# A change to a kernel

A Trainium2 kernel in raw Bass. Each change is traced through the code before it is run; then its result is given, and at the end why.

## The inputs

From the reference program:

~~~python
kernel_name = 'mk_adj_preln_d1_adj_r2_bb32ed'
_drawn_inputs = setup_inputs
def setup_inputs(seed: int=0):
    np.random.seed(seed)
    _w = jnp.asarray
    def _rec_inputs():
        import jax
        import jax.numpy as jnp
        _gk = jax.random.key(seed)
        x = -8.776e-05 + 1 * jax.random.normal(jax.random.fold_in(_gk, 1), (10000, 128), jnp.float32)
        _a = jax.random.bernoulli(jax.random.fold_in(_gk, 2), 0.0016, (10000, 10000))
        _a = jnp.logical_or(_a, jnp.eye(10000, dtype=bool))
        _af = _a.astype(jnp.float32)
        _af = _af * jax.random.uniform(jax.random.fold_in(_gk, 3), (10000, 10000), jnp.float32, 0.05, 1)
        adj = _af
        return (x, adj)
    x, adj = _rec_inputs()
    def _L0_gnn_setup():
        import jax, jax.numpy as jnp
        import numpy as np
        N_USER = 10000
        N_ITEM = 10000
        HID = 128
        key = jax.random.key(seed)
        k1, k2, k3, k4, k5, k6, k7 = jax.random.split(key, 7)
        scale = 1.0 / np.sqrt(HID)
        return {'user_feat': jax.random.normal(k1, (N_USER, HID), dtype=jnp.float32), 'item_feat': jax.random.normal(k2, (N_ITEM, HID), dtype=jnp.float32), 'adj': jax.random.uniform(k3, (N_USER, N_ITEM), dtype=jnp.float32), 'W_item': jax.random.uniform(k4, (HID, HID), dtype=jnp.float32, minval=-scale, maxval=scale), 'b_item': jax.random.uniform(k5, (HID,), dtype=jnp.float32, minval=-scale, maxval=scale), 'W_user': jax.random.uniform(k6, (HID, HID), dtype=jnp.float32, minval=-scale, maxval=scale), 'b_user': jax.random.uniform(k7, (HID,), dtype=jnp.float32, minval=-scale, maxval=scale)}
    _L0_gnn_all = _L0_gnn_setup()
    _L0_gnn_in = {k: v for k, v in _L0_gnn_all.items() if k in ('item_feat', 'W_item', 'b_item', 'W_user', 'b_user')}
    del _L0_gnn_all
    return {'x': x, 'adj': adj, 'L0_gnn_item_feat': _L0_gnn_in['item_feat'], 'L0_gnn_W_item': _L0_gnn_in['W_item'], 'L0_gnn_b_item': _L0_gnn_in['b_item'], 'L0_gnn_W_user': _L0_gnn_in['W_user'], 'L0_gnn_b_user': _L0_gnn_in['b_user']}
def setup_inputs(seed=0):
    import zlib
    import numpy as np
    out = dict(_drawn_inputs(seed))
    spreads = {}
    factors = {}
    for name, (base, spread) in spreads.items():
        noise = np.random.default_rng([zlib.crc32(name.encode()), seed]).standard_normal(out[name].shape)
        drawn = base * np.exp(spread * noise) if base else spread * noise
        out[name] = jnp.asarray(drawn.astype(out[name].dtype))
    for name, factor in factors.items():
        out[name] = (out[name] * factor).astype(out[name].dtype)
    return out
~~~

## The kernel

This version passes the check below.

~~~python
from contextlib import ExitStack
import concourse.bass as bass
from concourse import mybir
P = 128
N_USER = 10000
N_ITEM = 10000
HID = 128
EPS = 1e-5
ACC_BANKS = 4
BANK_PITCH = 512
SLOT_W = ACC_BANKS * BANK_PITCH
BANK_W = 512
GROUP_W = ACC_BANKS * BANK_W
GROUPS = -(-N_USER // GROUP_W)
LAST_BANK_W = N_USER - (GROUPS * ACC_BANKS - 1) * BANK_W
BLOCK = 32
SLICES = HID // BLOCK
UNIT_BLOCKS = BANK_W // BLOCK
GROUP_BLOCKS = GROUP_W // BLOCK
WARM_BLOCKS = P // BLOCK
RING_GAP = 96
CHUNKS = N_ITEM // P
REM = N_ITEM - CHUNKS * P
A_SLOTS = 8
S_SLOTS = 4
PAIR = 2
ROWS_BLOCK = 64
REM_ROWS = 3 * REM + 2
REM_HI = 2 * REM
DMA_SCRATCH = 8192
REM_AFTER = 30
TRIO = 3
TRIOS = CHUNKS // TRIO
TRIO_W = TRIO * P
H_BANKS = 2
LEAD = 2
ITEM_SLOTS = 2
PIECE_TRIOS = 2
PIECES = TRIOS // PIECE_TRIOS
PIECE_W = PIECE_TRIOS * TRIO_W
PIECE_TILES = PIECE_TRIOS * TRIO
UNITS = ACC_BANKS
BODY = 12
H_REM_AT = 28
BU_AT = 24
WU_AT = 4
FREE = 1
QUARTERED = 2
HALVED = 10
ROWS_AT = 14
SMALL_AFTER = 18
PARTS = ACC_BANKS - 1
WARM_FIRST = 5
WARM_THEN = 4
assert 0 < LAST_BANK_W <= BANK_W <= BANK_PITCH and BANK_W % BLOCK == 0 and SLICES * BLOCK == P
assert CHUNKS % TRIO == 0 and PIECES * PIECE_TRIOS == TRIOS
assert REM_ROWS <= ROWS_BLOCK and PAIR * ROWS_BLOCK <= P and ACC_BANKS % PAIR == 0
F32 = mybir.dt.float32
F32R = mybir.dt.float32r
ALU = mybir.AluOpType
ACT = mybir.ActivationFunctionType
AX_X = mybir.AxisListType.X
SUM_EVERY = 2
NORM_EVERY = 5
REM_EVERY = 4
FIRST = {"sum": 22, "mean": 30, "centre": 32, "square": 35, "sum_squares": 36, "wide_every": 4, "var": 51, "eps": 54, "sqrt": 57,
         "root": 58, "norm": 59, "user": 61, "rem_round": 50, "rem_subtract": 52, "rem": 66}
LATER = {"sum": 6, "mean": 15, "centre": 18, "square": 21, "sum_squares": 22, "wide_every": 5, "var": 40, "eps": 43, "sqrt": 46,
         "root": 47, "norm": 50, "turned": 53, "turned_lo": 54, "user": 57, "rem_round": 38, "rem_subtract": 40, "rem": 66}
X_AT = 14
AHEAD = 2
def unit_at(c, at, every):
    k, rest = divmod(c - at, every)
    return k if rest == 0 and 0 <= k < UNITS else None
def at_of(g, step):
    return (FIRST if g == 0 else LATER)[step]
def bank_w(g, k):
    return LAST_BANK_W if g == GROUPS - 1 and k == ACC_BANKS - 1 else BANK_W
def blocks(g, k):
    return slice(k * UNIT_BLOCKS, k * UNIT_BLOCKS + -(-bank_w(g, k) // BLOCK))
def parts_of(g, c):
    if g > 0 or c >= QUARTERED + HALVED:
        return 1
    return ACC_BANKS if c < QUARTERED else ACC_BANKS // 2
def parts_before(c):
    return sum(parts_of(0, i) - 1 for i in range(c))
def group_w(g):
    return sum(bank_w(g, k) for k in range(ACC_BANKS))
def graph_layer(nc, adj_tiles, adj_rem, item_t, x_slices, x_t, mean_of, w_item_and_bias, w_user_t, b_user, out_t):
    with ExitStack() as ctx:
        def sb(name, shape, dt=F32):
            return ctx.enter_context(nc.sbuf_tensor(name, shape, dt))
        def sem(name):
            return ctx.enter_context(nc.semaphore(name))
        wi_bi = sb("wi_bi", [P, 2, HID])
        wi, bi = wi_bi[:, 0, :], wi_bi[:, 1, :]
        wu_at = nc.sbuf_base
        wu = sb("wu", [P, HID])
        wu_lo = nc.alloc_sbuf_tensor_at("wu_lo", [P, HID], F32R, offset=wu_at)
        wu_hi = sb("wu_hi", [P, HID], F32R)
        sb("gap", [P, RING_GAP])
        hi_ring = sb("hi_ring", [P, S_SLOTS, SLOT_W], F32R)
        h_hi = sb("h_hi", [P, CHUNKS, HID], F32R)
        h_lo = sb("h_lo", [P, CHUNKS, HID], F32R)
        ring_at = nc.sbuf_base
        a_ring = sb("a_ring", [P, A_SLOTS, SLOT_W])
        lo_ring = nc.alloc_sbuf_tensor_at("lo_ring", [P, A_SLOTS, SLOT_W], F32R, offset=ring_at)
        a_rem = sb("a_rem", [P, PAIR, BANK_W])
        rem_parts = sb("rem_parts", [P, PAIR, BANK_W], F32R)
        h_rem = sb("h_rem", [P, HID], F32R)
        bu = sb("bu", [1, HID])
        bu_hi = sb("bu_hi", [1, HID], F32R)
        bu_lo = sb("bu_lo", [1, HID], F32R)
        items_at = nc.sbuf_base
        items = sb("items", [P, ITEM_SLOTS, PIECE_W])
        turned_hi = nc.alloc_sbuf_tensor_at("turned_hi", [P, 2, BANK_W], F32R, offset=items_at)
        turned_lo = nc.alloc_sbuf_tensor_at("turned_lo", [P, BANK_W], F32R, offset=items_at + 2 * BANK_W * 4)
        items_rem = sb("items_rem", [P, REM])
        h_full = sb("h_full", [P, H_BANKS, TRIO, HID])
        h_full_rem_at = nc.sbuf_base
        h_full_rem = sb("h_full_rem", [REM, HID])
        h_rem_lo = nc.alloc_sbuf_tensor_at("h_rem_lo", [REM, HID], F32R, offset=h_full_rem_at)
        spread = sb("spread", [P, P])
        y = sb("y", [P, ACC_BANKS, BANK_W])
        rows = sb("rows", [P, GROUP_BLOCKS, BLOCK])
        normed_t = sb("normed_t", [P, UNIT_BLOCKS, BLOCK])
        squares = normed_t
        stat = sb("stat", [P, 5, GROUP_BLOCKS])
        sums, var, std, inv, root = (stat[:, i, :] for i in range(5))
        banks = [[ctx.enter_context(nc.psum_tensor(f"acc{half}{k}", [P, 512], F32)) for k in range(ACC_BANKS)] for half in range(2)]
        h_banks, h_rem_bank, warm_bank = banks[1][2:4], banks[1][1], banks[1][0]
        def acc_of(g):
            return banks[g % 2]
        def columns_of(blocks_tile):
            return blocks_tile[:, :, :].rearrange("p b i -> p (b i)")
        def means_of(g):
            return banks[(g + 1) % 2][0][:, 0:GROUP_BLOCKS]
        def variances_of(g):
            return banks[(g + 1) % 2][0][:, GROUP_BLOCKS:2 * GROUP_BLOCKS]
        w_item_loaded = sem("w_item_loaded")
        user_loaded = sem("user_loaded")
        item_loaded = [sem(f"item_loaded{i}") for i in range(ITEM_SLOTS)]
        item_first_loaded = sem("item_first_loaded")
        item_rem_loaded = sem("item_rem_loaded")
        a_loaded = [sem(f"a_loaded{s}") for s in range(A_SLOTS)]
        part_hi = sem("part_hi")
        part_lo = sem("part_lo")
        rem_loaded = sem("rem_loaded")
        rem_moved = sem("rem_moved")
        rem_hi_set = sem("rem_hi_set")
        rem_lo_set = sem("rem_lo_set")
        h_rem_lo_set = sem("h_rem_lo_set")
        bu_hi_set = sem("bu_hi_set")
        bu_lo_set = sem("bu_lo_set")
        wu_hi_set = sem("wu_hi_set")
        wu_lo_set = sem("wu_lo_set")
        turned_hi_set = sem("turned_hi_set")
        turned_lo_set = sem("turned_lo_set")
        rows_loaded = [sem(f"rows_loaded{k}") for k in range(UNITS)]
        warm_set = sem("warm_set")
        spread_loaded = sem("spread_loaded")
        h_first_done = sem("h_first_done")
        h_first_summed = sem("h_first_summed")
        h_first_hi_set = sem("h_first_hi_set")
        h_first_lo_set = sem("h_first_lo_set")
        h_done = sem("h_done")
        h_summed = sem("h_summed")
        h_hi_set = sem("h_hi_set")
        h_lo_set = sem("h_lo_set")
        h_rem_done = sem("h_rem_done")
        h_rem_summed = sem("h_rem_summed")
        rem_set = sem("rem_set")
        hi_written = sem("hi_written")
        lo_written = sem("lo_written")
        chunk_used = [sem(f"chunk_used{s}") for s in range(S_SLOTS)]
        acc_done = sem("acc_done")
        y_ready = [sem(f"y_ready{k}") for k in range(ACC_BANKS)]
        stored = sem("stored")
        last_stored = sem("last_stored")
        rem_used = sem("rem_used")
        chain = sem("chain")
        summed = sem("summed")
        mean_ready = sem("mean_ready")
        centred_ready = sem("centred_ready")
        squares_ready = sem("squares_ready")
        squares_summed = sem("squares_summed")
        variance_done = sem("variance_done")
        var_ready = sem("var_ready")
        std_ready = sem("std_ready")
        root_ready = sem("root_ready")
        normed_ready = sem("normed_ready")
        normed_t_ready = sem("normed_t_ready")
        user_done = sem("user_done")
        x_loaded = sem("x_loaded")
        block = ctx.enter_context(nc.Block())
        @block.sync
        def _(sp):
            def load_piece(piece):
                slot = piece % ITEM_SLOTS
                if piece >= ITEM_SLOTS:
                    sp.wait_ge(h_done, PIECE_TRIOS * (piece - ITEM_SLOTS + 1))
                sp.dma_start(items[:, slot, :], item_t[:, piece * PIECE_W:(piece + 1) * PIECE_W]).then_inc(item_loaded[slot], 16)
            def load_tile(g, c):
                n = g * CHUNKS + c
                s, old = n % A_SLOTS, n - A_SLOTS
                if old >= 0:
                    sp.wait_ge(chunk_used[old % S_SLOTS], old // S_SLOTS + 1)
                sp.dma_start(a_ring[:, s, 0:group_w(g)], adj_tiles[n, :, 0:group_w(g)]).then_inc(a_loaded[s], 16)
            def load_rem(g):
                if g > 0:
                    sp.wait_ge(rem_lo_set, PAIR * g)
                for k in range(ACC_BANKS):
                    row, n = k % PAIR * ROWS_BLOCK, BANK_W
                    sp.dma_start(a_rem[row:row + REM_ROWS, k // PAIR, 0:n], adj_rem[g * ACC_BANKS + k, :, 0:n]).then_inc(rem_loaded, 16)
            def load_small():
                sp.dma_start(items_rem[:, :], item_t[:, CHUNKS * P:N_ITEM]).then_inc(item_rem_loaded, 16)
                sp.dma_start(wu[:, :], w_user_t).then_inc(user_loaded, 16)
                sp.dma_start(spread[:, :], mean_of).then_inc(spread_loaded, 16)
                sp.dma_start(bu[:, :], b_user).then_inc(user_loaded, 16)
            def store(k):
                sp.wait_ge(y_ready[k], GROUPS)
                sp.dma_start(out_t[GROUPS - 1, :, k, 0:bank_w(GROUPS - 1, k)], y[:, k, 0:bank_w(GROUPS - 1, k)]).then_inc(last_stored, 16)
            sp.dma_start(items[:, 0, 0:TRIO_W], item_t[:, 0:TRIO_W]).then_inc(item_first_loaded, 16)
            load_tile(0, 0)
            sp.dma_start(items[:, 0, TRIO_W:PIECE_W], item_t[:, TRIO_W:PIECE_W]).then_inc(item_loaded[0], 16)
            load_tile(0, 1)
            load_tile(0, 2)
            load_piece(1)
            for c in range(3, A_SLOTS):
                if c == PIECE_TILES:
                    load_piece(2)
                load_tile(0, c)
            for g in range(GROUPS):
                for c in range(CHUNKS):
                    if g == 0 and c == SMALL_AFTER:
                        load_small()
                    if c == REM_AFTER:
                        load_rem(g)
                    if g == 0 and c % PIECE_TILES == 0 and 2 <= c // PIECE_TILES < PIECES - 1:
                        load_piece(c // PIECE_TILES + 1)
                    if g > 0 or c >= A_SLOTS:
                        load_tile(g, c)
            for k in range(ACC_BANKS):
                store(k)
            sp.wait_ge(last_stored, 16 * ACC_BANKS)
        @block.gpsimd
        def _(pool):
            nc.gpsimd.memset(normed_t[:, 0:WARM_BLOCKS, :], 1.0).then_inc(warm_set, 1)
            def load_rows(g, k):
                pool.dma_start(rows[:, blocks(g, k), :], x_slices[g, :, blocks(g, k), :]).then_inc(rows_loaded[k], 16)
            def load_x(g, k):
                pool.dma_start(y[:, k, 0:bank_w(g, k)], x_t[g, :, k, 0:bank_w(g, k)]).then_inc(x_loaded, 16)
            def move_rem_weights():
                pool.wait_ge(h_rem_lo_set, 1)
                pool.wait_ge(bu_hi_set, 1)
                pool.wait_ge(bu_lo_set, 1)
                for part in range(PAIR):
                    row = part * ROWS_BLOCK
                    pool.dma_start(h_rem[row + REM:row + 2 * REM, :], h_rem_lo[:, :]).then_inc(rem_moved, 16)
                    pool.dma_start(h_rem[row + 3 * REM:row + 3 * REM + 1, :], bu_hi[:, :]).then_inc(rem_moved, 16)
                    pool.dma_start(h_rem[row + 3 * REM + 1:row + 3 * REM + 2, :], bu_lo[:, :]).then_inc(rem_moved, 16)
            for g in range(GROUPS):
                if g > 0:
                    for k in range(ACC_BANKS):
                        pool.wait_ge(y_ready[k], g)
                        pool.dma_start(out_t[g - 1, :, k, :], y[:, k, :]).then_inc(stored, 16)
                    pool.wait_ge(stored, g * (16 * ACC_BANKS))
                if g == 0:
                    for k in range(UNITS):
                        pool.wait_ge(hi_written, ROWS_AT + SUM_EVERY * k)
                        load_rows(0, k)
                for k in range(UNITS):
                    pool.wait_ge(hi_written, g * CHUNKS + X_AT + k * BODY)
                    load_x(g, k)
                    if (g, k) == (0, 1):
                        move_rem_weights()
                if g + 1 < GROUPS:
                    for k in range(UNITS):
                        pool.wait_ge(normed_t_ready, g * UNITS + k + 1)
                        load_rows(g + 1, k)
        @block.scalar
        def _(act):
            act.dma_start(wi_bi[:, :, :], w_item_and_bias).then_inc(w_item_loaded, 16)
            def tile_there(g, c):
                n = g * CHUNKS + c
                act.wait_ge(a_loaded[n % A_SLOTS], (n // A_SLOTS + 1) * 16)
            def slot_free(g, c):
                n = g * CHUNKS + c
                if n >= S_SLOTS:
                    act.wait_ge(chunk_used[n % S_SLOTS], n // S_SLOTS)
            def round_hi(g, c):
                n, cols = g * CHUNKS + c, slice(0, group_w(g))
                tile_there(g, c)
                slot_free(g, c)
                nc.scalar.copy(hi_ring[:, n % S_SLOTS, cols], a_ring[:, n % A_SLOTS, cols]).then_inc(hi_written, 1)
            def round_part(c, part, parts):
                s, r, w = c % A_SLOTS, c % S_SLOTS, GROUP_W // parts
                if part == 0:
                    tile_there(0, c)
                    slot_free(0, c)
                cols = slice(part * w, (part + 1) * w)
                nc.scalar.copy(hi_ring[:, r, cols], a_ring[:, s, cols]).then_inc(part_hi if part < parts - 1 else hi_written, 1)
            def h_first_round_hi():
                act.wait_ge(h_first_summed, 1)
                nc.scalar.copy(h_hi[:, 0, :], h_full[:, 0, 0, :]).then_inc(h_first_hi_set, 1)
            def h_round_hi(trio):
                if trio == 0:
                    act.wait_ge(h_summed, 1)
                    nc.scalar.copy(h_hi[:, 1:TRIO, :], h_full[:, 0, 1:TRIO, :]).then_inc(h_hi_set, 1)
                    return
                act.wait_ge(h_summed, trio + 1)
                nc.scalar.copy(h_hi[:, trio * TRIO:(trio + 1) * TRIO, :], h_full[:, trio % H_BANKS, :, :]).then_inc(h_hi_set, 1)
            def h_rem_round():
                act.wait_ge(h_rem_summed, 1)
                for part in range(PAIR):
                    for at in (0, REM_HI):
                        row = part * ROWS_BLOCK + at
                        nc.scalar.copy(h_rem[row:row + REM, :], h_full_rem[:, :]).then_inc(rem_set, 1)
            def bu_round():
                act.wait_ge(user_loaded, 2 * 16)
                nc.scalar.copy(bu_hi[:, :], bu[:, :]).then_inc(bu_hi_set, 1)
            def wu_round():
                nc.scalar.copy(wu_hi[:, :], wu[:, :]).then_inc(wu_hi_set, 1)
            def left_over_round(g, part):
                if part == 0:
                    act.wait_ge(rem_loaded, (g + 1) * (16 * ACC_BANKS))
                    if g > 0:
                        act.wait_ge(rem_used, g)
                rows_p = slice(part * ROWS_BLOCK, part * ROWS_BLOCK + REM_ROWS)
                nc.scalar.copy(rem_parts[rows_p, :, :], a_rem[rows_p, :, :]).then_inc(rem_hi_set, 1)
            def turned_round(g, k):
                u, v, n = g * UNITS + k, (g - 1) * UNITS + k, bank_w(g, k)
                act.wait_ge(normed_t_ready, u + 1)
                if v >= 2:
                    act.wait_ge(user_done, u - 1)
                nc.scalar.copy(turned_hi[:, v % 2, 0:n], columns_of(normed_t)[:, 0:n]).then_inc(turned_hi_set, 1)
            def square(g, k):
                u, b = g * UNITS + k, blocks(g, k)
                n = b.stop - b.start
                act.wait_ge(centred_ready, u + 1)
                if k > 0:
                    act.wait_ge(squares_summed, u)
                elif g == 1:
                    act.wait_ge(user_done, u)
                elif g > 1:
                    act.wait_ge(turned_lo_set, u - UNITS)
                nc.scalar.activation(squares[:, 0:n, :], rows[:, b, :], ACT.Square).then_inc(squares_ready, 1)
            def root_of_var(g):
                act.wait_ge(var_ready, g + 1)
                nc.scalar.activation(std, var, ACT.Sqrt).then_inc(std_ready, 1)
            for g in range(GROUPS):
                for c in range(CHUNKS):
                    parts = parts_of(g, c)
                    if parts > 1:
                        for part in range(parts):
                            if c == 0 and part == 0:
                                h_first_round_hi()
                            if c == 0 and part == 2:
                                h_round_hi(0)
                            round_part(c, part, parts)
                    else:
                        round_hi(g, c)
                    if g == 0 and c in (1, 4):
                        h_round_hi(1 if c == 1 else 2)
                    if g == 0 and c % TRIO == 0 and c >= 2 * TRIO and c // TRIO + 1 < TRIOS:
                        h_round_hi(c // TRIO + 1)
                    if g == 0 and c == BU_AT:
                        bu_round()
                    if g == 0 and c == H_REM_AT + 4:
                        h_rem_round()
                    if g == 1 and c == WU_AT:
                        wu_round()
                    if c - at_of(g, "rem_round") in (0, REM_EVERY):
                        left_over_round(g, (c - at_of(g, "rem_round")) // REM_EVERY)
                    k = unit_at(c, at_of(g, "square"), at_of(g, "wide_every"))
                    if k is not None:
                        square(g, k)
                    if c == at_of(g, "sqrt"):
                        root_of_var(g)
                    k = unit_at(c, at_of(g, "turned"), NORM_EVERY) if g > 0 else None
                    if k is not None:
                        turned_round(g, k)
        @block.vector
        def _(dve):
            def subtract_lo(g, c):
                n, cols = g * CHUNKS + c, slice(0, group_w(g))
                s, r = n % A_SLOTS, n % S_SLOTS
                dve.wait_ge(hi_written, n + 1)
                nc.vector.tensor_tensor(lo_ring[:, s, cols], a_ring[:, s, cols], hi_ring[:, r, cols], ALU.subtract).then_inc(lo_written, 1)
            def subtract_part(c, part, parts):
                s, r, w = c % A_SLOTS, c % S_SLOTS, GROUP_W // parts
                if part < parts - 1:
                    dve.wait_ge(part_hi, parts_before(c) + part + 1)
                else:
                    dve.wait_ge(hi_written, c + 1)
                cols = slice(part * w, (part + 1) * w)
                nc.vector.tensor_tensor(lo_ring[:, s, cols], a_ring[:, s, cols], hi_ring[:, r, cols],
                                        ALU.subtract).then_inc(part_lo if part < parts - 1 else lo_written, 1)
            def h_first_add_bias():
                dve.wait_ge(h_first_done, 1)
                nc.vector.tensor_tensor(h_full[:, 0, 0, :], h_rem_bank[:, 0:HID], bi, ALU.add).then_inc(h_first_summed, 1)
            def h_first_subtract_lo():
                dve.wait_ge(h_first_hi_set, 1)
                nc.vector.tensor_tensor(h_lo[:, 0, :], h_full[:, 0, 0, :], h_hi[:, 0, :], ALU.subtract).then_inc(h_first_lo_set, 1)
            def h_add_bias(trio):
                dve.wait_ge(h_done, trio + 1)
                if trio == 0:
                    nc.vector.tensor_tensor(h_full[:, 0, 1:TRIO, :], h_banks[0][:, HID:TRIO_W].rearrange("p (c d) -> p c d", d=HID),
                                            bi.unsqueeze(1).broadcast_to([P, TRIO - 1, HID]), ALU.add).then_inc(h_summed, 1)
                    return
                nc.vector.tensor_tensor(h_full[:, trio % H_BANKS, :, :],
                                        h_banks[trio % H_BANKS][:, 0:TRIO_W].rearrange("p (c d) -> p c d", d=HID),
                                        bi.unsqueeze(1).broadcast_to([P, TRIO, HID]), ALU.add).then_inc(h_summed, 1)
            def h_subtract_lo(trio):
                dve.wait_ge(h_hi_set, trio + 1)
                if trio == 0:
                    nc.vector.tensor_tensor(h_lo[:, 1:TRIO, :], h_full[:, 0, 1:TRIO, :], h_hi[:, 1:TRIO, :],
                                            ALU.subtract).then_inc(h_lo_set, 1)
                    return
                nc.vector.tensor_tensor(h_lo[:, trio * TRIO:(trio + 1) * TRIO, :], h_full[:, trio % H_BANKS, :, :],
                                        h_hi[:, trio * TRIO:(trio + 1) * TRIO, :], ALU.subtract).then_inc(h_lo_set, 1)
            def h_rem_add_bias():
                dve.wait_ge(h_rem_done, 1)
                nc.vector.tensor_tensor(h_full_rem[:, :], h_rem_bank[0:REM, 0:HID], bi[0:REM, :], ALU.add).then_inc(h_rem_summed, 1)
            def h_rem_subtract_lo():
                dve.wait_ge(rem_set, 2 * PAIR)
                nc.vector.tensor_tensor(h_rem_lo[:, :], h_full_rem[:, :], h_rem[0:REM, :], ALU.subtract).then_inc(h_rem_lo_set, 1)
            def bu_subtract_lo():
                dve.wait_ge(bu_hi_set, 1)
                nc.vector.tensor_tensor(bu_lo[:, :], bu[:, :], bu_hi[:, :], ALU.subtract).then_inc(bu_lo_set, 1)
            def wu_subtract_lo():
                dve.wait_ge(wu_hi_set, 1)
                dve.wait_ge(user_done, UNITS)
                nc.vector.tensor_tensor(wu_lo[:, :], wu[:, :], wu_hi[:, :], ALU.subtract).then_inc(wu_lo_set, 1)
            def left_over_subtract(g, part):
                rows_p = slice(part * ROWS_BLOCK + REM_HI, part * ROWS_BLOCK + REM_HI + REM)
                dve.wait_ge(rem_hi_set, g * PAIR + part + 1)
                nc.vector.tensor_tensor(rem_parts[rows_p, :, :], a_rem[rows_p, :, :], rem_parts[rows_p, :, :],
                                        ALU.subtract).then_inc(rem_lo_set, 1)
            def turned_subtract(g, k):
                u, v, n = g * UNITS + k, (g - 1) * UNITS + k, bank_w(g, k)
                dve.wait_ge(turned_hi_set, v + 1)
                if v > 0:
                    dve.wait_ge(user_done, u)
                nc.vector.tensor_tensor(turned_lo[:, 0:n], columns_of(normed_t)[:, 0:n], turned_hi[:, v % 2, 0:n],
                                        ALU.subtract).then_inc(turned_lo_set, 1)
            def sum_rows(g, k):
                b = blocks(g, k)
                dve.wait_ge(rows_loaded[k], 16 * (g + 1))
                nc.vector.reduce_sum(sums[:, b], rows[:, b, :], AX_X).then_inc(summed, 1)
            def wide(b):
                return [P, b.stop - b.start, BLOCK]
            def centre(g, k):
                b = blocks(g, k)
                dve.wait_ge(mean_ready, g + 1)
                nc.vector.tensor_tensor(rows[:, b, :], rows[:, b, :], means_of(g)[:, b].unsqueeze(2).broadcast_to(wide(b)),
                                        ALU.subtract).then_inc(centred_ready, 1)
            def sum_squares(g, k):
                u, b = g * UNITS + k, blocks(g, k)
                n = b.stop - b.start
                dve.wait_ge(squares_ready, u + 1)
                nc.vector.reduce_sum(sums[:, b], squares[:, 0:n, :], AX_X).then_inc(squares_summed, 1)
            def add_eps(g):
                n = blocks(g, UNITS - 1).stop
                dve.wait_ge(variance_done, g + 1)
                nc.vector.tensor_scalar(var[:, 0:n], variances_of(g)[:, 0:n], EPS, None, ALU.add).then_inc(var_ready, 1)
            steps = 4
            def root_step(g):
                dve.wait_ge(std_ready, g + 1)
                nc.vector.reciprocal(inv, std).then_inc(chain, 1)
                dve.wait_ge(chain, g * steps + 1)
                nc.vector.tensor_tensor(root, inv, var, ALU.mult).then_inc(chain, 1)
                dve.wait_ge(chain, g * steps + 2)
                nc.vector.tensor_tensor(inv, root, std, ALU.add).then_inc(chain, 1)
                dve.wait_ge(chain, g * steps + 3)
                nc.vector.tensor_scalar(root, inv, 0.5, None, ALU.mult).then_inc(chain, 1)
                dve.wait_ge(chain, g * steps + 4)
                nc.vector.reciprocal(inv, root).then_inc(root_ready, 1)
            def norm(g, k):
                u, b = g * UNITS + k, blocks(g, k)
                n = b.stop - b.start
                dve.wait_ge(root_ready, g + 1)
                nc.vector.scalar_tensor_tensor(out=rows[:, b, :], in0=rows[:, b, :], scalar=0.0,
                                               in1=inv[:, b].unsqueeze(2).broadcast_to(wide(b)), op0=ALU.max,
                                               op1=ALU.mult).then_inc(normed_ready, 1)
                dve.wait_ge(normed_ready, u + 1)
                if g == 0 and k > 0:
                    dve.wait_ge(user_done, u)
                nc.vector.transpose(normed_t[:, 0:n, :], rows[:, b, :]).then_inc(normed_t_ready, 1)
            def empty(g, k):
                cols = y[:, k, 0:bank_w(g, k)]
                dve.wait_ge(x_loaded, 16 * ACC_BANKS * (g + 1))
                if k < PARTS:
                    dve.wait_ge(acc_done, g * PARTS + k + 1)
                else:
                    n = (g + 1) * CHUNKS - 1
                    dve.wait_ge(chunk_used[n % S_SLOTS], n // S_SLOTS + 1)
                nc.vector.scalar_tensor_tensor(out=cols, in0=acc_of(g)[k][:, 0:bank_w(g, k)], scalar=0.0, in1=cols,
                                               op0=ALU.max, op1=ALU.add).then_inc(y_ready[k], 1)
            dve.wait_ge(w_item_loaded, 16)
            h_first_add_bias()
            h_add_bias(0)
            for g in range(GROUPS):
                for c in range(CHUNKS):
                    parts = parts_of(g, c)
                    if parts > 1:
                        for part in range(parts):
                            if c == 0 and part == 0:
                                h_first_subtract_lo()
                            if c == 0 and part == 3:
                                h_subtract_lo(0)
                            subtract_part(c, part, parts)
                            if c == 1 and part == parts // 2 - 1:
                                h_add_bias(1)
                    else:
                        subtract_lo(g, c)
                    if g == 0:
                        if c == 2:
                            h_subtract_lo(1)
                        if c == 3:
                            h_add_bias(2)
                        if c == 4:
                            h_subtract_lo(2)
                            h_add_bias(3)
                        if c % TRIO == 0 and c >= 2 * TRIO and c // TRIO + 1 < TRIOS:
                            h_subtract_lo(c // TRIO + 1)
                        if c % TRIO == 1 and c >= 2 * TRIO and c // TRIO + LEAD < TRIOS:
                            h_add_bias(c // TRIO + LEAD)
                        if c == BU_AT + 1:
                            bu_subtract_lo()
                        if c == H_REM_AT + 1:
                            h_rem_add_bias()
                        if c == H_REM_AT + 5:
                            h_rem_subtract_lo()
                    elif c == AHEAD - 1:
                        empty(g - 1, 0)
                        empty(g - 1, 1)
                    elif c == AHEAD:
                        empty(g - 1, 2)
                        empty(g - 1, 3)
                    if g == 1 and c == WU_AT + 1:
                        wu_subtract_lo()
                    if c - at_of(g, "rem_subtract") in (0, REM_EVERY):
                        left_over_subtract(g, (c - at_of(g, "rem_subtract")) // REM_EVERY)
                    if c == at_of(g, "eps"):
                        add_eps(g)
                    if c == at_of(g, "root"):
                        root_step(g)
                    k = unit_at(c, at_of(g, "sum"), SUM_EVERY)
                    if k is not None:
                        sum_rows(g, k)
                    k = unit_at(c, at_of(g, "centre"), at_of(g, "wide_every"))
                    if k is not None:
                        centre(g, k)
                    k = unit_at(c, at_of(g, "sum_squares"), at_of(g, "wide_every"))
                    if k is not None:
                        sum_squares(g, k)
                    k = unit_at(c, at_of(g, "norm"), NORM_EVERY)
                    if k is not None:
                        norm(g, k)
                    k = unit_at(c, at_of(g, "turned_lo"), NORM_EVERY) if g > 0 else None
                    if k is not None:
                        turned_subtract(g, k)
            for k in range(ACC_BANKS):
                empty(GROUPS - 1, k)
        @block.tensor
        def _(pe):
            def warm(times):
                for _ in range(times):
                    warm_in = normed_t[:, 0:WARM_BLOCKS, :].rearrange("p b i -> p (b i)")
                    nc.tensor.matmul(warm_bank[:, 0:P], warm_in, warm_in, start=True, stop=True, skip_group_check=True)
            def h_trio(trio):
                piece, part = divmod(trio, PIECE_TRIOS)
                slot, bank = piece % ITEM_SLOTS, h_banks[trio % H_BANKS]
                if trio == 0:
                    pe.wait_ge(item_first_loaded, 16)
                else:
                    pe.wait_ge(item_loaded[slot], 16 * (piece // ITEM_SLOTS + 1))
                if trio >= H_BANKS:
                    pe.wait_ge(h_summed, trio - H_BANKS + 1)
                for m in range(TRIO):
                    at = part * TRIO_W + m * P
                    out = h_rem_bank[:, 0:HID] if trio == 0 and m == 0 else bank[:, m * HID:(m + 1) * HID]
                    last = nc.tensor.matmul(out, items[:, slot, at:at + P], wi,
                                            start=(m == 0 or (trio, m) == (0, 1)), stop=True, skip_group_check=True)
                    if trio == 0 and m == 0:
                        last.then_inc(h_first_done, 1)
                last.then_inc(h_done, 1)
            def h_rem_product():
                pe.wait_ge(item_rem_loaded, 16)
                nc.tensor.matmul(h_rem_bank[0:REM, 0:HID], items_rem[:, :], wi,
                                 start=True, stop=True, skip_group_check=True).then_inc(h_rem_done, 1)
            def mean_product(g):
                n = blocks(g, UNITS - 1).stop
                if g > 0:
                    pe.wait_ge(y_ready[0], g)
                if g == 0:
                    pe.wait_ge(spread_loaded, 16)
                pe.wait_ge(summed, UNITS * (g + 1))
                nc.tensor.matmul(means_of(g)[:, 0:n], spread[:, :], sums[:, 0:n], start=True, stop=True,
                                 skip_group_check=True).then_inc(mean_ready, 1)
            def variance_product(g):
                n = blocks(g, UNITS - 1).stop
                pe.wait_ge(squares_summed, UNITS * (g + 1))
                nc.tensor.matmul(variances_of(g)[:, 0:n], spread[:, :], sums[:, 0:n], start=True, stop=True,
                                 skip_group_check=True).then_inc(variance_done, 1)
            def user_product(g, k):
                if (g, k) == (0, 0):
                    pe.wait_ge(user_loaded, 2 * 16)
                pe.wait_ge(normed_t_ready, g * UNITS + k + 1)
                columns = columns_of(normed_t)[:, 0:bank_w(g, k)]
                nc.tensor.matmul(acc_of(g)[k][:, 0:bank_w(g, k)], wu[:, :], columns, start=False, stop=False,
                                 skip_group_check=True).then_inc(user_done, 1)
            def user_parts(g, k):
                u, v, n, out = g * UNITS + k, (g - 1) * UNITS + k, bank_w(g, k), acc_of(g)[k]
                if v == 0:
                    pe.wait_ge(wu_lo_set, 1)
                pe.wait_ge(turned_hi_set, v + 1)
                nc.tensor.matmul(out[:, 0:n], wu_lo[:, :], turned_hi[:, v % 2, 0:n], start=False, stop=False, skip_group_check=True)
                nc.tensor.matmul(out[:, 0:n], wu_hi[:, :], turned_hi[:, v % 2, 0:n], start=False, stop=False, skip_group_check=True)
                pe.wait_ge(turned_lo_set, v + 1)
                nc.tensor.matmul(out[:, 0:n], wu_hi[:, :], turned_lo[:, 0:n], start=False, stop=False,
                                 skip_group_check=True).then_inc(user_done, 1)
            def left_over(g):
                if g == 0:
                    pe.wait_ge(rem_set, 2 * PAIR)
                    pe.wait_ge(rem_moved, 16 * 3 * PAIR)
                pe.wait_ge(rem_lo_set, PAIR * (g + 1))
                for k in range(ACC_BANKS):
                    row, n = k % PAIR * ROWS_BLOCK, bank_w(g, k)
                    rows_k = slice(row, row + REM_ROWS)
                    last = nc.tensor.matmul(acc_of(g)[k][:, 0:n], h_rem[rows_k, :], rem_parts[rows_k, k // PAIR, 0:n],
                                            start=False, stop=False, skip_group_check=True)
                last.then_inc(rem_used, 1)
            def tile(g, c):
                n, acc = g * CHUNKS + c, acc_of(g)
                s, r = n % A_SLOTS, n % S_SLOTS
                parts = parts_of(g, c)
                for k in range(ACC_BANKS):
                    part, within = divmod(k, ACC_BANKS // parts)
                    if within == 0 and part < parts - 1:
                        pe.wait_ge(part_hi, parts_before(c) + part + 1)
                    elif within == 0:
                        pe.wait_ge(hi_written, n + 1)
                    if c == 0 and g > 1:
                        pe.wait_ge(y_ready[k], g - 1)
                    cols = slice(k * BANK_W, k * BANK_W + bank_w(g, k))
                    hi, lo = hi_ring[:, r, cols], lo_ring[:, s, cols]
                    nc.tensor.matmul(acc[k][:, 0:bank_w(g, k)], h_lo[:, c, :], hi, start=(c == 0), stop=False, skip_group_check=True)
                    nc.tensor.matmul(acc[k][:, 0:bank_w(g, k)], h_hi[:, c, :], hi, start=False, stop=False, skip_group_check=True)
                    if within == 0 and part < parts - 1:
                        pe.wait_ge(part_lo, parts_before(c) + part + 1)
                    elif within == 0:
                        pe.wait_ge(lo_written, n + 1)
                    last = nc.tensor.matmul(acc[k][:, 0:bank_w(g, k)], h_hi[:, c, :], lo, start=False, stop=(c == CHUNKS - 1),
                                            skip_group_check=True)
                    if k == PARTS:
                        last.then_inc(chunk_used[r], 1)
                    elif c == CHUNKS - 1:
                        last.then_inc(acc_done, 1)
            pe.wait_ge(warm_set, 1)
            warm(WARM_FIRST)
            pe.wait_ge(w_item_loaded, 16)
            h_trio(0)
            warm(WARM_THEN)
            for g in range(GROUPS):
                if g == 1:
                    pe.wait_ge(h_summed, TRIOS)
                    pe.wait_ge(h_rem_summed, 1)
                for c in range(CHUNKS):
                    if g == 0:
                        if c == 1:
                            h_trio(1)
                        if c in (TRIO, TRIO + 1):
                            h_trio(c - 1)
                        if c % TRIO == 0 and c >= 2 * TRIO and c // TRIO + LEAD < TRIOS:
                            h_trio(c // TRIO + LEAD)
                        if c == H_REM_AT:
                            h_rem_product()
                    if c == at_of(g, "mean"):
                        mean_product(g)
                    if c == at_of(g, "var"):
                        variance_product(g)
                    k = unit_at(c, at_of(g, "user"), NORM_EVERY)
                    if k is not None and g == 0:
                        user_product(g, k)
                    elif k is not None:
                        user_parts(g, k)
                    if c == at_of(g, "rem"):
                        left_over(g)
                    if g == 0 and c == 0:
                        pe.wait_ge(h_first_lo_set, 1)
                    elif g == 0 and (c == 1 or c % TRIO == 0):
                        pe.wait_ge(h_lo_set, c // TRIO + 1)
                    tile(g, c)
def kernel(x, adj, L0_gnn_item_feat, L0_gnn_W_item, L0_gnn_b_item, L0_gnn_W_user, L0_gnn_b_user):
    import numpy as np
    import concourse.bacc as bacc
    from concourse.bass_utils import run_bass_kernel_spmd
    x, adj = np.asarray(x), np.asarray(adj)
    full = CHUNKS * P
    tiles = np.zeros((GROUPS * GROUP_W, CHUNKS, P), np.float32)
    tiles[:N_USER] = adj[:, :full].reshape(N_USER, CHUNKS, P)
    left = np.zeros((GROUPS * GROUP_W, REM), np.float32)
    left[:N_USER] = adj[:, full:]
    left_rows = np.ones((GROUPS * ACC_BANKS, REM_ROWS, BANK_W), np.float32)
    for part in range(3):
        left_rows[:, part * REM:(part + 1) * REM] = left.reshape(GROUPS * ACC_BANKS, BANK_W, REM).transpose(0, 2, 1)
    x_padded = np.zeros((GROUPS * GROUP_W, HID), np.float32)
    x_padded[:N_USER] = x
    arrays = {
        "adj_tiles": tiles.reshape(GROUPS, GROUP_W, CHUNKS, P).transpose(0, 2, 3, 1).reshape(GROUPS * CHUNKS, P, GROUP_W),
        "adj_rem": left_rows,
        "item_t": np.asarray(L0_gnn_item_feat).T,
        "x_slices": x_padded.reshape(GROUPS, GROUP_BLOCKS, BLOCK, SLICES, BLOCK).transpose(0, 3, 2, 1, 4).reshape(GROUPS, P, GROUP_BLOCKS, BLOCK),
        "x_t": x_padded.reshape(GROUPS, ACC_BANKS, BANK_W, HID).transpose(0, 3, 1, 2),
        "mean_of": np.tile(np.eye(BLOCK, dtype=np.float32) / HID, (SLICES, SLICES)),
        "w_item_and_bias": np.stack([np.asarray(L0_gnn_W_item).T, np.tile(np.asarray(L0_gnn_b_item).reshape(1, HID), (P, 1))], axis=1),
        "w_user_t": np.asarray(L0_gnn_W_user).T,
        "b_user": np.asarray(L0_gnn_b_user).reshape(1, HID),
    }
    nc = bacc.Bacc("TRN2", target_bir_lowering=False, num_devices=1, dynamic_dma_scratch_size=DMA_SCRATCH)
    given, args = {}, []
    for name, a in arrays.items():
        a = np.ascontiguousarray(a)
        given[f"in_{name}"] = a
        args.append(nc.dram_tensor(f"in_{name}", a.shape, mybir.dt.from_np(a.dtype), kind="ExternalInput").ap())
    out_t = nc.dram_tensor("out_t", (GROUPS, HID, ACC_BANKS, BANK_W), F32, kind="ExternalOutput").ap()
    graph_layer(nc, *args, out_t)
    r = run_bass_kernel_spmd(nc, [given], core_ids=[0])
    return np.ascontiguousarray(r.results[0]["out_t"].transpose(0, 2, 3, 1).reshape(GROUPS * GROUP_W, HID)[:N_USER])
~~~

## The check

Each version is built for the chip and then run in the instruction-level simulator with its race detector on. The run must end, and the outputs must be finite and agree with the reference within bounds. A version can fail by a data race, a semaphore race, a deadlock, NaN or inf, wrong values, a read of memory that it has not written, or a refusal by the build. The simulator fills memory that was never written with NaN and refuses most reads of bytes that still belong to an earlier tile.

## Change 1, to the kernel above

~~~diff
--- before.py
+++ after.py
@@ -21,8 +21,8 @@
 RING_GAP = 96
 CHUNKS = N_ITEM // P
 REM = N_ITEM - CHUNKS * P
-A_SLOTS = 8
-S_SLOTS = 4
+A_SLOTS = 6
+S_SLOTS = 6
 PAIR = 2
 ROWS_BLOCK = 64
 REM_ROWS = 3 * REM + 2
~~~

### Trace

1. The diff has one hunk with two constants.
   - `A_SLOTS` 8 → 6 resizes `a_ring`/`lo_ring` and the list `a_loaded`. It changes every `n % A_SLOTS`, the prologue `range(3, A_SLOTS)` and the test `c >= A_SLOTS` in sync.
   - `S_SLOTS` 4 → 6 resizes `hi_ring` and `chunk_used`, and changes every `n % S_SLOTS` and `n // S_SLOTS`.

2. Space per partition: one slot is 2048 × 4 = 8192 bytes. Before, 8 + 4 = 12 slots; after, 6 + 6 = 12 slots. The total is unchanged, and the aliases take their offsets from `nc.sbuf_base`, so `lo_ring` still lies on `a_ring`. Two more semaphores in `chunk_used` and two fewer in `a_loaded` cancel.

3. Does a DMA overwrite an `a_ring` slot too early? `load_tile` for n = 6 has old = 0, s = 0, and waits `chunk_used[0]` ≥ 1, which tile 0's last matmul gives. For n = 100, old = 94: slot 4, wait `chunk_used[4]` ≥ 16; tiles 4, 10, ..., 94 are 16 increments. For n = 389, old = 383: slot 5, wait ≥ 64, and 383 is the 64th tile of residue 5. That matmul waited on `lo_written`, which follows ACT's read and DVE's read, so all readers are behind it.

4. Does ACT overwrite `hi_ring` early? `slot_free` at n = 6 waits `chunk_used[0]` ≥ 1; at n = 100, `chunk_used[4]` ≥ 16, meaning tile 94 is done. The previous tenant of the slot is n − 6, so the line closes it. `tile_there` at n = 6 waits `a_loaded[0]` ≥ 32, the second load of slot 0, which also holds.

5. The prologue of sync depends on `A_SLOTS` in another way. `PIECE_TILES` = 2 × 3 = 6. The loop `for c in range(3, A_SLOTS)` holds `if c == PIECE_TILES: load_piece(2)`. Before, c ran 3..7 and reached 6. Now c runs 3, 4, 5. Is piece 2 loaded elsewhere?

6. The main loop loads pieces under `c % PIECE_TILES == 0 and 2 <= c // PIECE_TILES < PIECES - 1`. At c = 6 the quotient is 1, which fails. At c = 12 it issues `load_piece(3)`, at c = 18 `load_piece(4)`, up to piece 12 at c = 66. The explicit calls cover piece 0 in two parts and piece 1. No printed line loads piece 2.

7. Who needs piece 2? `h_trio(4)` has piece 2, slot 0, and waits `item_loaded[0]` ≥ 16 × (2 // 2 + 1) = 32. Increments to `item_loaded[0]` so far: 16 from the second part of piece 0 (the first part goes to `item_first_loaded`). The next is piece 4's, at c = 18.

8. Trace of PE: h_trio(0) before the loop, h_trio(1) at c = 1, h_trio(2) at c = 3, h_trio(3) at c = 4 (pieces 0 and 1, both loaded). At c = 6, 6 // 3 + 2 = 4, so `h_trio(4)` is issued before `tile(0, 6)` and stops at 16 of 32.

9. Can sync get to piece 4 meanwhile? Tiles 6..11 wait for tiles 0..5, which PE finishes. At c = 12, `load_piece(3)` waits `h_done` ≥ 4, met by trios 0..3. Then `load_tile(0, 12)` waits `chunk_used[0]` ≥ 2, which is tile 6, behind PE's stopped wait. Sync stops there. Even past it, `load_piece(4)` needs `h_done` ≥ 6, which includes trios 4 and 5.

10. The others: DVE at c = 7 calls `h_add_bias(4)` and waits `h_done` ≥ 5; it stops. ACT at c = 6 rounds trio 3, whose `h_summed` ≥ 4 came from DVE at c = 4, and then stops at tile 8, since DVE's stop does not hold `hi_written` but c = 9 asks `h_round_hi(4)`, `h_summed` ≥ 5.

11. Correction to step 10: ACT's tile 8 needs `chunk_used[2]` ≥ 1, from tile 2, which is met. Tile 9 is also rounded, and ACT stops at `h_round_hi(4)`. Pool waits `hi_written` ≥ 14 and ACT reached 10. Nothing is left that could raise `item_loaded[0]`.

12. Is a race met before the stop? Early tiles use fresh slots; the `part_hi` and `part_lo` counts use `parts_before`, untouched by the constants. Tiles 6 to 9 on ACT are covered by step 4. The items slot 0 is never rewritten, and `load_piece(3)` rewrites slot 1 only after `h_done` ≥ 4, so no read races with a load. No uninitialised read occurs: the matmul that the wait holds back would read columns that piece 0 has already written.

13. Forecast: ring reuse stays ordered and space fits, but piece 2's load vanishes, and PE waits for ever at chunk 6 of group 0 on every schedule. The expected failure is a deadlock.

Verdict before the run: it deadlocks (chance of passing: 2 in 100).

### Result

The version deadlocked.

~~~text
DeadlockException: Deadlock detected!
simulate(): machine quiescent with 18 timeline(s) still parked — deadlock:
  core 0 I-1071: parked on SemWait { wait: SyncWait { sync_type: semaphore, id: 136, ant_name: Some("h_summed"), wait_mode: sem_ge_imm, wait_value: Some(5), wait_reg: None }, receive_overhead_ns: 8 }
  core 0 I-2462: parked on SemWait { wait: SyncWait { sync_type: semaphore, id: 135, ant_name: Some("h_done"), wait_mode: sem_ge_imm, wait_value: Some(5), wait_reg: None }, receive_overhead_ns: 7 }
  core 0 I-3859: parked on SemWait { wait: SyncWait { sync_type: semaphore, id: 102, ant_name: Some("item_loaded0"), wait_mode: sem_ge_imm, wait_value: Some(32), wait_reg: None }, receive_overhead_ns: 12 }
[cut]
~~~

## Trying a fix

Steps 5 to 8 found it: `A_SLOTS = 6` ends the prologue before `load_piece(2)`. Hence `item_loaded0` awaits 32, with `h_done` ≥ 5 and `h_summed` ≥ 5 parked behind it; the message is cut. Piece 2 must be issued once, so the main loop should admit quotient 1.

~~~diff
--- before.py
+++ after.py
@@ -237,5 +237,5 @@
                     if c == REM_AFTER:
                         load_rem(g)
-                    if g == 0 and c % PIECE_TILES == 0 and 2 <= c // PIECE_TILES < PIECES - 1:
+                    if g == 0 and c % PIECE_TILES == 0 and 1 <= c // PIECE_TILES < PIECES - 1:
                         load_piece(c // PIECE_TILES + 1)
                     if g > 0 or c >= A_SLOTS:
~~~

At c = 6 sync issues piece 2 before tile 6, after `h_done` ≥ 2, so `item_loaded[0]` reaches 32 and the loop covers pieces 2 to 12 once each. The prologue stops at c = 5, so there is no double load. Both rings and the two constants stay, with 12 slots in all. The remaining risk is a later wait or race that the early stop hid; the reuse counts and the remainder, norm and user steps show none. Chance of passing: 93 in 100.

The patched version passed the check.

The run confirms that one issue of piece 2 frees the parked waits, and that both rings of 6 hold in the simulator; the patched version was not run on a chip. The patch cures the fault and gives up no part of the change. The prologue's `if c == PIECE_TILES:` with its `load_piece(2)` is now dead and should go: with `A_SLOTS` above 6 it would load piece 2 a second time.

## Why change 1 failed

A wait for at least a count ends only if the program issues enough increments. Before the change `A_SLOTS` was 8, so the prologue reached c = 6 and issued the load there; the main loop's lower bound of 2 relied on that.

A chip would hang too, since no instruction that can still be reached supplies the missing increments: piece 4's load, the next on `item_loaded[0]`, lies behind sync's own stopped wait; the Trainium skill's page "Debugging Trainium Hangs" names unsatisfiable semaphore waits as a usual cause. The chip case is not run.

The trace in hindsight. Steps 5 to 8 decided it, and they hold.

Step 10 is false where it says that ACT "then stops at tile 8". Tile 8 asks `chunk_used[2]` ≥ 1, given by tile 2, and ACT rounds tile 9 as well before parking in `h_round_hi(4)`. Step 11 corrects this, and its count of 10 for `hi_written` against Pool's 14 holds.

The result confirms the three waits named in steps 7 and 10. The pass of the patched version supports the ring counts of steps 3 and 4 under the simulator. No step rested on left-out lines.

To carry over. When a ring depth changes, check each prologue loop bounded by it for side work tied to a fixed index, and count whether every load that a later semaphore wait expects is still issued.
